# A change to a kernel

A Trainium2 kernel in raw Bass. Each change is traced through the code before it is run; then its result is given, and at the end why.

## The inputs

From the reference program:

~~~python
kernel_name = 'mk_sandwich_d1_jaxref_r8_baf5f8'
~~~

The reference program's inputs, by name, type and shape:

~~~text
L0_attn_x: float32 [4, 1024, 128]
L0_attn_w_qkv: float32 [384, 128]
L0_attn_w_out: float32 [128, 128]
L0_attn_sorf_signs: float32 [16, 4, 3, 64]
L0_attn_sorf_scales: float32 [16, 4, 64]
L0_ffn_gate_w: float32 [8, 128]
L0_ffn_gate_b: float32 [8]
L0_ffn_w1: float32 [8, 128, 512]
L0_ffn_b1: float32 [8, 512]
L0_ffn_w2: float32 [8, 512, 128]
L0_ffn_b2: float32 [8, 128]
~~~

## The kernel

This version passes the check below. Parts that the changes do not touch are left out, as marked.

~~~python
from contextlib import ExitStack
import numpy as np
import concourse.bass as bass
from concourse import mybir
F32 = mybir.dt.float32
F16 = mybir.dt.float16
I32 = mybir.dt.int32
U32 = mybir.dt.uint32
ALU = mybir.AluOpType
ACT = mybir.ActivationFunctionType
AX = mybir.AxisListType
P = 128
NC, L, E = 4, 1024, 128
NT = L // P
CH = 4
NH, D, M = 16, 8, 32
HG = P // M
NG = NH // HG
W = HG * (D + 1)
SP_ = 64
HALF = D // 2
NX, HID = 8, 512
HC = HID // P
N = NC * L
TT = N // P
NB = (2 * N + NX * (P - 1)) // P
LN_EPS = 1e-5
DEN_EPS = 1e-6
UN = 4
def bc(ap, axis, n):
    shape = list(ap.shape)
    shape.insert(axis, n)
    return ap.unsqueeze(axis).to_broadcast(shape)
def sandwich_kernel(nc, x, wqk, wv, wo, sgn1, sgn2, sgn3, scl, gate_w, gate_b, w1, b1, w2, b2,
                    had, hadp, hmask, smask, cost, sint, out):
    x_d = x.rearrange("(t p) e -> p t e", p=P)
    out_d = out.rearrange("(t p) e -> p t e", p=P)
    xn_d = nc.dram_tensor("xn_rows", (N, 2 * E), F16, kind="Internal").ap()
    y_d = nc.dram_tensor("y_rows", (2 * N + UN * P, E), F32, kind="Internal").ap()
    xn_v = xn_d.rearrange("(t p) e -> p t e", p=P)
    y_v = y_d[0:2 * N, :].rearrange("(t p) e -> p t e", p=P)
    with ExitStack() as ctx:
        def sb(name, shape, dt=F32):
            return ctx.enter_context(nc.sbuf_tensor(name, shape, dt))
        def sem(name):
            return ctx.enter_context(nc.semaphore(name))
        bank = [ctx.enter_context(nc.psum_tensor(f"bank{i}", [P, 512], F32)) for i in range(8)]
        T_BANK, V_BANK, Z_BANK, S_BANK = bank[0], bank[1], bank[2], bank[3]
        QK_BANK, PHI_BANK = bank[4:6], bank[6:8]
        x_sb = sb("x_sb", [P, TT, E])
        x2_sb = x_sb
# ... lines 52 to 57 left out
        cos_sb, sin_sb = sb("cos_sb", [P, NT, E]), sb("sin_sb", [P, NT, 2 * E])
        sorf = sb("sorf", [P, NH, M])
        mhalf = sb("mhalf", [P, CH])
        carrier = sb("carrier", [P, 3])
        sm_sb = sb("sm_sb", [P, W])
        had_sb, hadp_sb = sb("had_sb", [SP_, SP_]), sb("hadp_sb", [SP_, P])
        s1_sb, s2_sb, s3_sb = sb("s1_sb", [SP_, P]), sb("s2_sb", [SP_, NH]), sb("s3_sb", [SP_, NH])
# ... lines 65 to 70 left out
        xn = sb("xn", [P, NT, E])
        xT = sb("xT", [P, L])
        rc, rs_ = sb("rc", [P, 2, 512]), sb("rs_", [P, 2, 512])
        rot = sb("rot", [P, NT, 2 * E])
# ... lines 75 to 86 left out
        zst, zmv = sb("zst", [P, 2, CH, 6]), sb("zmv", [P, 2, CH, 2])
        zvp, zr = sb("zvp", [P, 2, CH]), sb("zr", [P, 2, CH])
        z_sb = sb("z_sb", [P, 2, CH, E])
# ... lines 90 to 95 left out
        w2s = sb("w2s", [P, NX, HC, 2, E], F16)
# ... lines 97 to 102 left out
        rows = kphi[:, :, :].rearrange("p t f -> p (t f)")
# ... lines 104 to 109 left out
        gates = sb("gates", [P, 2, TT])
# ... lines 111 to 113 left out
        count, nblk, bend, ones8 = (sb(n, [P, NX]) for n in ("count", "nblk", "bend", "ones8"))
# ... lines 115 to 124 left out
        idx = sb("idx", [P, 2, NB], U32)
        gat_i, sca_i = sb("gat_i", [P, UN], U32), sb("sca_i", [P, UN], U32)
        taken = [0]
        def carve(a, b, dt=F32):
            words = a * b * (1 if dt == F32 else 2) // (1 if dt == F32 else 4)
            flat = qphi[:, :, :].rearrange("p g l -> p (g l)")[:, taken[0]:taken[0] + words]
            taken[0] += words
            return (flat if dt == F32 else flat.bitcast(dt)).rearrange("p (a b) -> p a b", a=a)
        xg, xgT = carve(UN, 2 * E, F16), carve(2, 2 * E, F16)
        hid_h, hid_l = carve(2, HID, F16), carve(2, HID, F16)
        y_part, y_sb = carve(2, E), carve(UN, E)
        XG_BANK, H_BANK, Y_BANK = bank[0:2], bank[4:6], bank[6:8]
        IDX_BANK, RANK_BANK, TOTAL_BANK = bank[2], bank[4], bank[5]
        y1 = xn[:, :, :].rearrange("p (q t) e -> p q t e", q=2)
        y2 = xT[:, :].rearrange("p (q t e) -> p q t e", q=2, e=E)
        o_sb = rot[:, 0:CH, :].rearrange("p t f -> p (t f)").rearrange("p (q t e) -> p q t e", q=2, e=E)
        s = {k: sem(k) for k in (
            "route_const", "sm_sub", "sm_exp", "masks", "ranked", "hot_ready", "hot_used", "idx_done",
            "idx_ready", "eb_ready", "gi_ready", "si_ready", "xg_done", "xg_copied", "h_done", "hi_ready",
            "lo_ready", "y_done", "yp_ready", "y_ready", "w_ready", "u_done", "f_var", "f_rstd", "f_norm",
            "o_ready", "g_land0", "g_land1", "g_land2", "g_land3", "s_land0", "s_land1", "s_land2", "s_land3",
            "y_ld0", "g_carried", "s_carried", "y_ld1", "o_st0", "o_st1",
            "x_first", "x_rest", "ld_set", "ld_proj", "ld_cos", "ld_sin", "ld_gate", "ld_w0", "ld_w1",
            "ld_b", "pool_const", "dve_done", "act_own", "pool_own", "h_split", "l_split",
            "b_zero", "b_ready", "t2_done", "t3_done", "u_ready", "sorf_ready",
# ... lines 150 to 155 left out
        S = type("Sems", (), s)
        block = ctx.enter_context(nc.Block())
        def drive(step):
            step(-1, False, False, True)
            step(0, False, True, True)
            return step
        @block.sync
        def _(sp):
            sp.dma_start(x_sb[:, 0:NT, :], x_d[:, 0:NT, :]).then_inc(S.x_first, 16)
            sp.dma_start(wqk_sb[:, :], wqk).then_inc(S.ld_proj, 16)
            sp.dma_start(wv_sb[:, :], wv).then_inc(S.ld_proj, 16)
            for dst, src in ((had_sb[:, :], had), (hadp_sb[:, :], hadp), (s2_sb[:, :], sgn2),
                             (s3_sb[:, :], sgn3), (s1_sb[:, :], sgn1.to_broadcast([SP_, P])),
                             (hm_sb[:, :], hmask), (scl_sb[:, :], scl.to_broadcast([P, NH * M]))):
                sp.dma_start(dst, src).then_inc(S.ld_set, 16)
            for q in range(2):
                sp.dma_start(cos_sb[:, CH * q:CH * q + CH, :], cost[:, CH * q:CH * q + CH, :])\
                    .then_inc(S.ld_cos, 16)
                sp.dma_start(sin_sb[:, :, q * E:(q + 1) * E], sint).then_inc(S.ld_sin, 16)
            sp.dma_start(x_sb[:, NT:, :], x_d[:, NT:, :]).then_inc(S.x_rest, 16)
            for dst, src in ((wo_sb[:, :], wo), (sm_sb[:, :], smask), (gw_sb[:, :], gate_w),
                             (gb_sb[:, :], gate_b.to_broadcast([P, NX]))):
                sp.dma_start(dst, src).then_inc(S.ld_gate, 16)
            for half in range(2):
                sp.dma_start(b1_sb[32 * half:32 * half + NX * HC, :],
                             b1.rearrange("e (c m) -> (e c) m", m=P)).then_inc(S.ld_b, 16)
            sp.wait_ge(S.b_zero, 1)
            for half in range(2):
                sp.dma_start(b2_sb[32 * half:32 * half + NX, :], b2).then_inc(S.ld_b, 16)
            for k in range(2 * NX):
                e, second = k // 2, k % 2
                if k >= 2:
                    sp.wait_ge(S.l_split, k - 1)
                src = w2[e].rearrange("(c p) o -> p c o", p=P) if second else w1[e]
                dst = stage[:, k % 2, :]
                dst = dst.rearrange("p (c o) -> p c o", c=HC) if second else dst
                sp.dma_start(dst, src).then_inc(S.ld_w1 if second else S.ld_w0, 16)
            def store(c, h):
                sp.wait_ge(S.hl_ready, 2 * c + h + 1)
                sp.dma_start(xn_v[:, bass.ds(NT * c + CH * h, CH), :], hl[:, h, :, :])\
                    .then_inc(S.hl_st1 if h else S.hl_st0, 16)
            def step(c, prev, cur, nxt):
                if prev:
                    store(c - 1, 1)
                if cur:
                    store(c, 0)
# ... lines 202 to 205 left out
            step(NC, True, False, False)
            for i in range(UN):
                sp.wait_ge(s[f"s_land{i}"], 16 * ((NB - i + UN - 1) // UN))
            chunks = TT // CH
            def load(k, i):
                for half, dst in enumerate((y1, y2)):
                    sp.dma_start(dst[:, i, :, :], y_v[:, bass.ds(TT * half + CH * (k + i), CH), :])\
                        .then_inc(s[f"y_ld{i}"], 16)
            def put(k, i):
                sp.wait_ge(S.o_ready, k + i + 1)
                sp.dma_start(out_d[:, bass.ds(CH * (k + i), CH), :], o_sb[:, i, :, :]).then_inc(s[f"o_st{i}"], 16)
            load(0, 0)
            load(0, 1)
            with sp.Fori(0, chunks // 2 - 1) as pair:
                k = 2 * pair
                for i in range(2):
                    put(k, i)
                    load(k + 2, i)
            put(chunks - 2, 0)
            put(chunks - 2, 1)
            for i in range(2):
                sp.wait_ge(s[f"o_st{i}"], 16 * chunks // 2)
        @block.gpsimd
        def _(pool):
            own = [0]
            def settle(ins):
                ins.then_inc(S.pool_own, 1)
                own[0] += 1
                pool.wait_ge(S.pool_own, own[0])
# ... lines 235 to 239 left out
            def route_constants():
# ... lines 241 to 262 left out
                ins.then_inc(S.route_const, 1)
            def power(src, dst, h, have, value, done):
                pool.wait_ge(have, value)
                pool.tensor_tensor(dst[:, h, :], src[:, h, :], mhalf[:, :], ALU.pow).then_inc(done, 1)
            def add_rotated(c, p):
                pool.wait_ge(S.rope_read, 4 * c + p + 1)
                pool.tensor_tensor(
                    rot[:, 2 * p:2 * p + 2, :].rearrange("p t f -> p (t f)"),
                    rc[:, p % 2, :], rs_[:, p % 2, :], ALU.add).then_inc(S.rot_ready, 1)
            def add_x(c, h):
                pool.wait_ge(S.z_read, 2 * c + h + 1)
                pool.tensor_tensor(x2_sb[:, bass.ds(NT * c + CH * h, CH), :],
                                   x_sb[:, bass.ds(NT * c + CH * h, CH), :], z_sb[:, h, :, :],
                                   ALU.add).then_inc(S.x2_ready, 1)
            def scale_v(c, h):
                pool.wait_ge(S.e_ready, 2 * c + h + 1)
                pool.wait_ge(S.v_copied, 2 * c + h + 1)
                ts = slice(CH * h, CH * h + CH)
                pool.tensor_tensor(
                    vext[:, ts, :].rearrange("p t (h d) -> p (t h) d", d=D + 1)[:, :, 0:D],
                    v_sb[:, ts, :].rearrange("p t (h d) -> p (t h) d", d=D),
                    bc(ek[:, ts, :].rearrange("p t h -> p (t h)"), 2, D),
                    ALU.mult).then_inc(S.vext_ready, 1)
            def finish_add(k):
                pool.wait_ge(S.f_norm, k + 1)
                if k >= 2:
                    pool.wait_ge(s[f"o_st{k % 2}"], 16 * (k // 2))
                pool.tensor_tensor(o_sb[:, k % 2, :, :], x2_sb[:, CH * k:CH * k + CH, :],
                                   z_sb[:, k % 2, :, :], ALU.add).then_inc(S.o_ready, 1)
            def step(c, prev, cur, nxt):
                if prev:
                    power(zvp, zr, 1, S.z_var, 2 * c, S.z_rstd)
                if nxt:
                    for h in range(2):
                        power(vpe, rstd, h, S.ln1_var, 2 * c + 3 + h, S.ln1_rstd)
                if prev:
                    add_x(c - 1, 1)
                    power(yvp, yr, 1, S.y_var, 2 * c, S.y_rstd)
                if nxt:
                    add_rotated(c + 1, 0)
                    add_rotated(c + 1, 1)
                if cur:
                    power(zvp, zr, 0, S.z_var, 2 * c + 1, S.z_rstd)
                if nxt:
                    add_rotated(c + 1, 2)
                    add_rotated(c + 1, 3)
                if cur:
                    add_x(c, 0)
                    power(yvp, yr, 0, S.y_var, 2 * c + 1, S.y_rstd)
                if nxt:
                    scale_v(c + 1, 0)
                    scale_v(c + 1, 1)
# ... lines 315 to 330 left out
            step(NC, True, False, False)
            for q in (S.hl_st0, S.hl_st1):
                pool.wait_ge(q, 16 * NC)
            def carry(b, col, carried):
                if not (isinstance(b, int) and b == 0):
                    pool.wait_ge(carried, b)
                pool.tensor_tensor(carrier[0:1, col:col + 1], mhalf[0:1, 0:1], mhalf[0:1, 0:1], ALU.add)\
                    .then_inc(carried, 1)
            def gather(b, i):
                if not (isinstance(b, int) and b < UN):
                    pool.wait_ge(S.xg_done, b - UN + 1)
                pool.wait_ge(S.gi_ready, b + 1)
                carry(b, 1, S.g_carried)
                pool.indirect_dma_start(
                    out=xg[:, i, :], out_offset=None, in_=xn_d,
                    in_offset=bass.IndirectOffsetOnAxis(ap=gat_i[:, i:i + 1], axis=0))\
                    .then_inc(s[f"g_land{i}"], 16)
            def scatter(b, i):
                pool.wait_ge(S.y_ready, b + 1)
                carry(b, 2, S.s_carried)
                pool.indirect_dma_start(
                    out=y_d, out_offset=bass.IndirectOffsetOnAxis(ap=sca_i[:, i:i + 1], axis=0),
                    in_=y_sb[:, i, :], in_offset=None).then_inc(s[f"s_land{i}"], 16)
            def block_step(n, i):
                if not (isinstance(n, int) and n >= NB):
                    gather(n, i)
                if not (isinstance(n, int) and n < 3):
                    scatter(n - 3, (i - 3) % UN)
            rounds(pool, block_step, 0, NB + 3, 3)
            for k in range(TT // CH):
                pool.wait_ge(S.f_var, k + 1)
                pool.tensor_tensor(zr[:, k % 2, :], zvp[:, k % 2, :], mhalf[:, :], ALU.pow).then_inc(S.f_rstd, 1)
                if k:
                    finish_add(k - 1)
            finish_add(TT // CH - 1)
        @block.scalar
        def _(act):
            def split(k):
                e, second = k // 2, k % 2
                act.wait_ge(S.ld_w1 if second else S.ld_w0, 16 * (e + 1))
                src = stage[:, k % 2, :]
                if second:
                    act.activation(w2s[:, e, :, 0, :], src.rearrange("p (c o) -> p c o", c=HC),
                                   ACT.Copy).then_inc(S.h_split, 1)
                else:
                    act.activation(w1h[:, e, :], src, ACT.Copy).then_inc(S.h_split, 1)
            def copy(src, dst, have, value, done):
                act.wait_ge(have, value)
                act.activation(dst, src, ACT.Copy).then_inc(done, 1)
            def features_k(c, t):
                act.wait_ge(S.pk_done, NT * c + t + 1)
                act.activation(kphi[:, t, :], PHI_BANK[t % 2][:, :], ACT.Exp).then_inc(S.ek_done, 1)
            def features_q(c, j):
                act.wait_ge(S.pq_done, 2 * NG * c + j + 1)
                h, g = j // NG, j % NG
                act.activation(qphi[:, g, 512 * h:512 * h + 512], PHI_BANK[j % 2][:, :],
                               ACT.Exp).then_inc(S.eq_done, 1)
            def square(c, p):
                act.wait_ge(S.rot_ready, 4 * c + p + 1)
                if p >= 2:
                    act.wait_ge(S.nrm_ready, 4 * c + p - 1)
                else:
                    if not (isinstance(c, int) and c == 0):
                        act.wait_ge(S.nrm_ready, 4 * c + p - 1)
                act.activation(sq[:, p % 2, :], rot[:, 2 * p:2 * p + 2, :].rearrange("p t f -> p (t f)"),
                               ACT.Square).then_inc(S.sq_done, 1)
            def factors(c, h):
                act.wait_ge(S.nrm_ready, 4 * c + 2 * h + 2)
                ts = slice(CH * h, CH * h + CH)
                act.activation(eq_all[:, bass.ds(NT * c + CH * h, CH), :], nrm[:, ts, 0, :], ACT.Exp, scale=-0.5)
                act.activation(vext[:, ts, :].rearrange("p t (h d) -> p t h d", d=D + 1)[:, :, :, D],
                               nrm[:, ts, 1, :], ACT.Exp, scale=-0.5)
                act.activation(ek[:, ts, :], nrm[:, ts, 1, :], ACT.Exp, scale=-0.5).then_inc(S.e_ready, 1)
            def copy_rot(c, h):
                copy(V_BANK[:, :], qT[:, 512 * h:512 * h + 512], S.rt_done, 4 * c + 2 * h + 1, S.rt_copied)
                copy(T_BANK[:, :], kT[:, 512 * h:512 * h + 512], S.rt_done, 4 * c + 2 * h + 2, S.rt_copied)
            def step(c, prev, cur, nxt):
                if cur:
                    for t in range(6):
                        features_k(c, t)
                if prev:
                    copy(T_BANK[:, :], x2T[:, 0, :], S.x2t_done, 2 * c - 1, S.x2t_copied)
                if cur:
                    features_k(c, 6)
                    features_k(c, 7)
                    features_q(c, 0)
                    features_q(c, 1)
                if prev:
                    copy(T_BANK[:, :], x2T[:, 1, :], S.x2t_done, 2 * c, S.x2t_copied)
                if cur:
                    for j in range(2, 2 * NG):
                        features_q(c, j)
                if nxt:
                    copy(T_BANK[:, :], xT[:, 0:512], S.xt_done, 2 * c + 3, S.xt_copied)
                    copy(V_BANK[:, :], xT[:, 512:1024], S.xt_done, 2 * c + 4, S.xt_copied)
                    copy(V_BANK[:, :], v_sb[:, 0:CH, :].rearrange("p t f -> p (t f)"),
                         S.v_done, 2 * c + 3, S.v_copied)
                    square(c + 1, 0)
                    square(c + 1, 1)
                if cur:
                    copy(T_BANK[:, :], attT[:, 0, :], S.at_done, 2 * c + 1, S.at_copied)
                if nxt:
                    copy(V_BANK[:, :], v_sb[:, CH:, :].rearrange("p t f -> p (t f)"),
                         S.v_done, 2 * c + 4, S.v_copied)
                if cur:
                    copy(T_BANK[:, :], attT[:, 1, :], S.at_done, 2 * c + 2, S.at_copied)
                if nxt:
                    square(c + 1, 2)
                    square(c + 1, 3)
                    copy_rot(c + 1, 0)
                    factors(c + 1, 0)
                    copy_rot(c + 1, 1)
                    factors(c + 1, 1)
# ... lines 444 to 450 left out
            step(NC, True, False, False)
            act.wait_ge(S.sm_sub, 1)
            act.activation(expo, prob, ACT.Exp).then_inc(S.sm_exp, 1)
            def block_step(n, i):
                if not (isinstance(n, int) and (n < 1 or n > NB)):
                    act.wait_ge(S.h_done, n)
                    act.activation(hid_h[:, (i - 1) % 2, :], H_BANK[(i - 1) % 2][:, :], ACT.Relu)\
                        .then_inc(S.hi_ready, 1)
                if not (isinstance(n, int) and n < 2):
                    act.wait_ge(S.y_done, n - 1)
                    act.activation(y_part[:, i % 2, :], Y_BANK[i % 2][:, E:2 * E], ACT.Copy)\
                        .then_inc(S.yp_ready, 1)
            rounds(act, block_step, 0, NB + 2, 2)
            for k in range(TT // CH):
                act.wait_ge(s[f"y_ld{k % 2}"], 32 * (k // 2 + 1))
                for t in range(CH):
                    ins = act.activation(y1[:, k % 2, t, :], y1[:, k % 2, t, :], ACT.Copy,
                                         scale=gates[:, 0, CH * k + t:CH * k + t + 1])
                ins.then_inc(S.u_done, 1)
        @block.tensor
        def _(pe):
            pe.wait_ge(S.pool_const, 1)
            def transposes(dst, tiles, done):
                for i, src in enumerate(tiles):
                    ins = pe.transpose(dst[:, P * i:P * i + P], src, ident[:, :])
                ins.then_inc(done, 1)
            def x_transposes(c, h):
                pe.wait_ge(S.xn_ready, 2 * c + h + 1)
                transposes(V_BANK if h else T_BANK, [xn[:, CH * h + t, :] for t in range(CH)], S.xt_done)
# ... lines 480 to 495 left out
            def rot_transposes(c, h, k):
                transposes(T_BANK if k else V_BANK,
                           [rot[:, CH * h + t, E * k:E * k + E] for t in range(CH)], S.rt_done)
            def phi_k(c, t):
                pe.matmul(PHI_BANK[t % 2][:, :], kT[:, P * t:P * t + P],
                          sorf[:, :, :].rearrange("p h m -> p (h m)"), start=True, stop=True).then_inc(S.pk_done, 1)
            def sums(c, t):
                pe.wait_ge(S.ek_done, NT * c + t + 1)
                if t % CH == 0:
                    pe.wait_ge(S.vext_ready, 2 * c + t // CH + 1)
                if t == 0 and not (isinstance(c, int) and c == 0):
                    pe.wait_ge(S.s_ready, c)
                for g in range(NG):
                    ins = pe.matmul(S_BANK[:, W * g:W * g + W], kphi[:, t, P * g:P * g + P],
                                    vext[:, t, W * g:W * g + W], start=(t == 0 and g == 0), stop=(t == NT - 1),
                                    skip_group_check=True)
                if t == NT - 1:
                    ins.then_inc(S.s_done, 1)
            def phi_q(c, j):
                if j < 2:
                    pe.wait_ge(S.ek_done, NT * c + NT - 1 + j)
                else:
                    pe.wait_ge(S.eq_done, 2 * NG * c + j - 1)
                h, g = j // NG, j % NG
                pe.matmul(PHI_BANK[j % 2][:, :], sorf[:, HG * g:HG * g + HG, :].rearrange("p h m -> p (h m)"),
                          qT[:, 512 * h:512 * h + 512], start=True, stop=True).then_inc(S.pq_done, 1)
# ... lines 522 to 535 left out
            def att_transposes(c, h):
                pe.wait_ge(S.nu_read, 4 * c + 2 * h + 2)
                transposes(T_BANK, [att[:, CH * h + t, :] for t in range(CH)], S.at_done)
            def out_project(c, h):
                pe.wait_ge(S.at_copied, 2 * c + h + 1)
                for t in range(CH):
                    ins = pe.matmul(Z_BANK[:, E * t:E * t + E], attT[:, h, P * t:P * t + P], wo_sb[:, :],
                                    start=True, stop=True)
                ins.then_inc(S.z_done, 1)
            def x2_transposes(c, h):
                pe.wait_ge(S.xn2_ready, 2 * c + h + 1)
                transposes(T_BANK, [xn2[:, h, t, :] for t in range(CH)], S.x2t_done)
            def logits(c, h):
                pe.wait_ge(S.x2t_copied, 2 * c + h + 1)
                for t in range(CH):
                    ins = pe.matmul(Z_BANK[:, NX * t:NX * t + NX], x2T[:, h, P * t:P * t + P], gw_sb[:, :],
                                    start=True, stop=True)
                ins.then_inc(S.lg_done, 1)
# ... lines 554 to 647 left out
            def place(j, i, first):
                pe.wait_ge(S.hot_ready, j + i + 1)
                pe.matmul(IDX_BANK[:, 0:2 * NB], hot_r[:, i, :], hot_b[:, i, :], start=first, stop=False,
                          skip_group_check=True).then_inc(S.hot_used, 1)
# ... lines 652 to 657 left out
            def gather_transposes(b, i):
                q = i % 2
                pe.wait_ge(s[f"g_land{i}"], landed(b, i))
                if not (isinstance(b, int) and b < 2):
                    pe.wait_ge(S.xg_copied, b - 1)
                dst = XG_BANK[q][:, 0:E].bitcast(F16)
                for k in range(2):
                    ins = pe.transpose(dst[:, E * k:E * k + E], xg[:, i, E * k:E * k + E], ident16[:, :])
                ins.then_inc(S.xg_done, 1)
            def hidden(b, q, e):
                pe.wait_ge(S.xg_copied, b + 1)
# ... lines 669 to 681 left out
            def output(b, q, e):
                pe.wait_ge(S.lo_ready, b + 1)
                if not (isinstance(b, int) and b < 2):
                    pe.wait_ge(S.y_ready, b - 1)
                dst = Y_BANK[q]
                for c in range(HC):
# ... lines 688 to 696 left out
            expert_of = {}
            def block_step(n, i):
                if not (isinstance(n, int) and n >= NB):
                    gather_transposes(n, i)
                if not (isinstance(n, int) and (n < 1 or n > NB)):
                    hidden(n - 1, (i - 1) % 2, expert_of[i - 1])
                if not (isinstance(n, int) and n < 2):
                    output(n - 2, i % 2, expert_of[i - 2])
            def experts_from(n, count):
                _, values = nc.values_load_multi_w_load_instructions(
                    ebi[0:1, bass.ds(n, count)], engines=(pe.engine,), min_val=0, max_val=NX - 1)
                return values
            def expert_round(n, count, first):
                for k, v in enumerate(experts_from(n, min(count + 1, NB + 2 - n) if isinstance(n, int) else count + 1)):
                    expert_of[first - 2 + k] = v
            rounds(pe, block_step, 0, NB + 2, 2, expert_round)
        @block.vector
        def _(dve):
            done = [0]
            base = [0]
            def mark(ins):
                ins.then_inc(S.dve_done, 1)
                done[0] += 1
            def settle():
                dve.wait_ge(S.dve_done, base[0] + done[0])
            def statistics(tiles, st, m, v, h, ready):
                for t, src in enumerate(tiles):
                    ins = dve.bn_stats(st[:, h, t, :], src)
                mark(ins)
                settle()
                dve.tensor_copy(carrier[:, 0:1], mhalf[:, 0:1])
                for t in range(CH):
                    ins = dve.bn_aggr(m[:, h, t, :], st[:, h, t, :])
                mark(ins)
                settle()
                dve.tensor_scalar(v[:, h, :], m[:, h, :, 1], LN_EPS, None, ALU.add).then_inc(ready, 1)
            def normalise(dst, src, m, r, h, finished):
                for t in range(CH):
                    ins = dve.tensor_scalar(dst[t], src[t], m[:, h, t, 0:1], r[:, h, t:t + 1],
                                            ALU.subtract, ALU.mult)
                ins.then_inc(finished, 1)
            def x_tiles(c, h):
                return [x_sb[:, bass.ds(NT * c + CH * h + t, 1), :].rearrange("p o e -> p (o e)")
                        for t in range(CH)]
# ... lines 741 to 757 left out
            def squares(c, p):
                dve.wait_ge(S.sq_done, 4 * c + p + 1)
                dve.tensor_reduce(
                    nrm[:, 2 * p:2 * p + 2, :, :].rearrange("p t a h -> p (t a) h"),
                    sq[:, p % 2, :].rearrange("p (a s h i) -> p a h s i", a=4, s=2, i=HALF),
                    AX.XY, ALU.add).then_inc(S.nrm_ready, 1)
            def mask_sums(c):
                dve.wait_ge(S.s_done, c + 1)
                dve.tensor_tensor(s_sb[:, :].rearrange("p (g w) -> p g w", g=NG),
                                  S_BANK[:, 0:NG * W].rearrange("p (g w) -> p g w", g=NG),
                                  bc(sm_sb[:, :], 1, NG), ALU.mult).then_inc(S.s_ready, 1)
# ... lines 769 to 787 left out
            def z_tiles():
                return [Z_BANK[:, E * t:E * t + E] for t in range(CH)]
            def z_statistics(c, h):
                dve.wait_ge(S.z_done, 2 * c + h + 1)
                statistics(z_tiles(), zst, zmv, zvp, h, S.z_var)
            def z_normalise(c, h):
                dve.wait_ge(S.z_rstd, 2 * c + h + 1)
                normalise([z_sb[:, h, t, :] for t in range(CH)], z_tiles(), zmv, zr, h, S.z_read)
            def x2_tiles(c, h):
                return [x2_sb[:, bass.ds(NT * c + CH * h + t, 1), :].rearrange("p o e -> p (o e)")
                        for t in range(CH)]
            def y_statistics(c, h):
                dve.wait_ge(S.x2_ready, 2 * c + h + 1)
                statistics(x2_tiles(c, h), yst, ymv, yvp, h, S.y_var)
            def y_normalise(c, h):
                dve.wait_ge(S.y_rstd, 2 * c + h + 1)
                normalise([xn2[:, h, t, :] for t in range(CH)], x2_tiles(c, h), ymv, yr, h, S.xn2_ready)
                dve.wait_ge(S.xn2_ready, 2 * c + h + 1)
                if not (isinstance(c, int) and c == 0):
                    dve.wait_ge(S.hl_st1 if h else S.hl_st0, 16 * c)
                mark(dve.tensor_copy(hl[:, h, :, 0:E], xn2[:, h, :, :]))
                settle()
                dve.tensor_tensor(hl[:, h, :, E:2 * E], xn2[:, h, :, :], hl[:, h, :, 0:E],
                                  ALU.subtract).then_inc(S.hl_ready, 1)
            def read_logits(c, h):
                dve.wait_ge(S.lg_done, 2 * c + h + 1)
                dve.tensor_tensor(logit[:, bass.ds(NT * c + CH * h, CH), :],
                                  Z_BANK[:, 0:NX * CH].rearrange("p (t e) -> p t e", e=NX),
                                  bc(gb_sb[:, :], 1, CH), ALU.add).then_inc(S.lg_read, 1)
            def step(c, prev, cur, nxt):
                if prev:
                    z_statistics(c - 1, 1)
                if nxt:
                    for h in range(2):
                        statistics(x_tiles(c + 1, h), bst, mv, vpe, h, S.ln1_var)
                if prev:
                    z_normalise(c - 1, 1)
                if nxt:
                    for h in range(2):
                        dve.wait_ge(S.ln1_rstd, 2 * c + 3 + h)
                        normalise([xn[:, CH * h + t, :] for t in range(CH)], x_tiles(c + 1, h), mv, rstd, h,
                                  S.xn_ready)
                if prev:
                    y_statistics(c - 1, 1)
                    y_normalise(c - 1, 1)
                    read_logits(c - 1, 0)
                if cur:
                    mask_sums(c)
                if prev:
                    read_logits(c - 1, 1)
                if cur:
                    divide(c, 0)
                    divide(c, 1)
                if nxt:
                    rope(c + 1, 0)
                    rope(c + 1, 1)
                if cur:
                    divide(c, 2)
                    divide(c, 3)
                    z_statistics(c, 0)
                if nxt:
                    squares(c + 1, 0)
                    squares(c + 1, 1)
                    rope(c + 1, 2)
                if cur:
                    z_normalise(c, 0)
                if nxt:
                    rope(c + 1, 3)
                    squares(c + 1, 2)
                    squares(c + 1, 3)
                if cur:
                    y_statistics(c, 0)
                    y_normalise(c, 0)
# ... lines 861 to 871 left out
            def by_head(ap):
                return ap.rearrange("k (s h i) -> k s h i", s=2, i=HALF)
# ... lines 874 to 910 left out
            def link(ins):
                mark(ins)
                settle()
# ... lines 914 to 927 left out
            def choose(src, gate, one, k):
                link(dve.tensor_reduce(gates[:, gate, :], src, AX.X, ALU.max))
                link(dve.tensor_tensor(tokens(hit), src, bc(gates[:, gate, :], 2, NX), ALU.is_equal))
                link(dve.tensor_tensor(tokens(cand), tokens(hit), bc(tie[:, :], 1, TT), ALU.mult))
                link(dve.tensor_reduce(red[:, 3 + k, :], tokens(cand), AX.X, ALU.max))
                link(dve.tensor_tensor(tokens(one), tokens(cand), bc(red[:, 3 + k, :], 2, NX), ALU.is_equal))
# ... lines 934 to 961 left out
            def hot(j, i, reuse):
                if reuse:
                    dve.wait_ge(S.hot_used, j + i + 1 - UN)
                at = bass.ds(j + i, 1)
                dve.tensor_scalar(hot_r[:, i, :], iota_r[:, :], row[:, at], None, ALU.is_equal)
                dve.tensor_scalar(hot_b[:, i, 0:NB], iota_b[:, :], blk[:, at], part1[:, :],
                                  ALU.is_equal, ALU.mult)
                dve.tensor_scalar(hot_b[:, i, NB:2 * NB], iota_b[:, :], blk[:, at], jtab[:, at],
                                  ALU.is_equal, ALU.mult).then_inc(S.hot_ready, 1)
            for i in range(UN):
                hot(0, i, False)
# ... lines 973 to 988 left out
            def block_step(n, i):
                q = i % 2
                if not (isinstance(n, int) and n >= NB):
                    dve.wait_ge(S.xg_done, n + 1)
                    dve.tensor_copy(xgT[:, q, :], XG_BANK[q][:, 0:E].bitcast(F16)).then_inc(S.xg_copied, 1)
                    if not (isinstance(n, int) and n >= NB - AHEAD):
                        next_rows(n + AHEAD, (i + AHEAD) % UN)
                if not (isinstance(n, int) and (n < 1 or n > NB)):
                    dve.wait_ge(S.hi_ready, n)
                    dve.scalar_tensor_tensor(out=hid_l[:, 1 - q, :], in0=H_BANK[1 - q][:, :], scalar=0.0,
                                             in1=hid_h[:, 1 - q, :], op0=ALU.max, op1=ALU.subtract)\
                        .then_inc(S.lo_ready, 1)
                if not (isinstance(n, int) and n < 2):
                    dve.wait_ge(S.yp_ready, n - 1)
                    k = (i - 2) % UN
                    if not (isinstance(n, int) and n < UN + 2):
                        dve.wait_ge(s[f"s_land{k}"], scattered(n - 2, k))
                    dve.tensor_copy(sca_i[:, k:k + 1], idx[:, 1, bass.ds(n - 2, 1)])
                    dve.tensor_tensor(y_sb[:, k, :], Y_BANK[q][:, 0:E], y_part[:, q, :], ALU.add)\
                        .then_inc(S.y_ready, 1)
            def next_rows(b, i):
                if not (isinstance(b, int) and b < UN):
                    dve.wait_ge(s[f"g_land{i}"], scattered(b, i))
                dve.tensor_copy(gat_i[:, i:i + 1], idx[:, 0, bass.ds(b, 1)]).then_inc(S.gi_ready, 1)
            for b in range(AHEAD):
                next_rows(b, b)
            rounds(dve, block_step, 0, NB + 2, 2)
            for k in range(TT // CH):
                q = k % 2
                dve.wait_ge(S.u_done, k + 1)
                for t in range(CH):
                    ins = dve.scalar_tensor_tensor(out=y2[:, q, t, :], in0=y2[:, q, t, :],
                                                   scalar=gates[:, 1, CH * k + t:CH * k + t + 1],
                                                   in1=y1[:, q, t, :], op0=ALU.mult, op1=ALU.add)
                link(ins)
                tiles = [y2[:, q, t, :] for t in range(CH)]
                statistics(tiles, zst, zmv, zvp, q, S.f_var)
                dve.wait_ge(S.f_rstd, k + 1)
                if k >= 2:
                    dve.wait_ge(S.o_ready, k - 1)
                normalise([z_sb[:, q, t, :] for t in range(CH)], tiles, zmv, zr, q, S.f_norm)
MARKS = 30
AHEAD = 3
def rounds(engine, step, first, end, straight, before=None):
    n = first
    head = -(-max(straight, AHEAD) // UN) * UN
    loops = (NB - AHEAD - head) // UN
    for start in range(first, head, UN):
        if before:
            before(start, UN, 0)
        for i in range(UN):
            step(start + i, i)
    with engine.Fori(head // UN, head // UN + loops) as k:
        m = UN * k
        if before:
            before(m, UN, 0)
        for i in range(UN):
            step(m + i, i)
    for start in range(head + UN * loops, end, UN):
        count = min(UN, end - start)
        if before:
            before(start, count, 0)
        for i in range(count):
            step(start + i, i)
def landed(b, i):
    return (b - i) * (16 // UN) + 16
def scattered(b, i):
    return (b - i) * (16 // UN)
def _constants():
# ... lines 1058 to 1060 left out
    rows = np.arange(P)
    half, head, i = rows // (P // 2), rows // HALF % NH, rows % HALF
# ... lines 1063 to 1068 left out
    cost = np.tile(cos, (1, P // HALF))
    sint = np.concatenate([np.tile(-sin, (1, NH)), np.tile(sin, (1, NH))], axis=1)
    def tiles(a):
        return np.ascontiguousarray(a.reshape(NT, P, P).transpose(1, 0, 2).astype(np.float32))
    return dict(had=had, hadp=hadp, hmask=hmask, smask=smask, cost=tiles(cost), sint=tiles(sint))
def kernel(L0_attn_x, L0_attn_w_qkv, L0_attn_w_out, L0_attn_sorf_signs, L0_attn_sorf_scales,
# ... lines 1075 to 1091 left out
    args = [nc.dram_tensor(k, v.shape, mybir.dt.from_np(v.dtype), kind="ExternalInput").ap()
            for k, v in named.items()]
    out = nc.dram_tensor("out", (N, E), F32, kind="ExternalOutput").ap()
# ... lines 1095 to 1098 left out
~~~

## The check

Each version is built for the chip and then run in the instruction-level simulator with its race detector on. The run must end, and the outputs must be finite and agree with the reference within bounds. A version can fail by a data race, a semaphore race, a deadlock, NaN or inf, wrong values, a read of memory that it has not written, or a refusal by the build. The simulator fills memory that was never written with NaN and refuses most reads of bytes that still belong to an earlier tile.

## Change 1, to the kernel above

~~~diff
--- before.py
+++ after.py
@@ -26,6 +26,7 @@
 NB = (2 * N + NX * (P - 1)) // P
 LN_EPS = 1e-5
 DEN_EPS = 1e-6
+CHUNKS = TT // CH
 UN = 4
 def bc(ap, axis, n):
     shape = list(ap.shape)
@@ -58,7 +59,7 @@
         cos_sb, sin_sb = sb("cos_sb", [P, NT, E]), sb("sin_sb", [P, NT, 2 * E])
         sorf = sb("sorf", [P, NH, M])
         mhalf = sb("mhalf", [P, CH])
-        carrier = sb("carrier", [P, 3])
+        carrier = sb("carrier", [P, 2])
         sm_sb = sb("sm_sb", [P, W])
         had_sb, hadp_sb = sb("had_sb", [SP_, SP_]), sb("hadp_sb", [SP_, P])
         s1_sb, s2_sb, s3_sb = sb("s1_sb", [SP_, P]), sb("s2_sb", [SP_, NH]), sb("s3_sb", [SP_, NH])
@@ -135,15 +136,16 @@
         y_part, y_sb = carve(2, E), carve(UN, E)
         XG_BANK, H_BANK, Y_BANK = bank[0:2], bank[4:6], bank[6:8]
         IDX_BANK, RANK_BANK, TOTAL_BANK = bank[2], bank[4], bank[5]
-        y1 = xn[:, :, :].rearrange("p (q t) e -> p q t e", q=2)
-        y2 = xT[:, :].rearrange("p (q t e) -> p q t e", q=2, e=E)
-        o_sb = rot[:, 0:CH, :].rearrange("p t f -> p (t f)").rearrange("p (q t e) -> p q t e", q=2, e=E)
+        y1 = rows.rearrange("p (t e) -> p t e", e=E)
+        y2 = w2s[:, :, :, :, :].rearrange("p x c h e -> p (x c h e)").bitcast(F32)\
+            .rearrange("p (t e) -> p t e", e=E)
+        zb = sb("zb", [P, 2, CH])
         s = {k: sem(k) for k in (
             "route_const", "sm_sub", "sm_exp", "masks", "ranked", "hot_ready", "hot_used", "idx_done",
             "idx_ready", "eb_ready", "gi_ready", "si_ready", "xg_done", "xg_copied", "h_done", "hi_ready",
             "lo_ready", "y_done", "yp_ready", "y_ready", "w_ready", "u_done", "f_var", "f_rstd", "f_norm",
             "o_ready", "g_land0", "g_land1", "g_land2", "g_land3", "s_land0", "s_land1", "s_land2", "s_land3",
-            "y_ld0", "g_carried", "s_carried", "y_ld1", "o_st0", "o_st1",
+            "y_ld", "carried", "f_bias", "o_st",
             "x_first", "x_rest", "ld_set", "ld_proj", "ld_cos", "ld_sin", "ld_gate", "ld_w0", "ld_w1",
             "ld_b", "pool_const", "dve_done", "act_own", "pool_own", "h_split", "l_split",
             "b_zero", "b_ready", "t2_done", "t3_done", "u_ready", "sorf_ready",
@@ -206,25 +208,16 @@
             step(NC, True, False, False)
             for i in range(UN):
                 sp.wait_ge(s[f"s_land{i}"], 16 * ((NB - i + UN - 1) // UN))
-            chunks = TT // CH
-            def load(k, i):
+            def load(k):
                 for half, dst in enumerate((y1, y2)):
-                    sp.dma_start(dst[:, i, :, :], y_v[:, bass.ds(TT * half + CH * (k + i), CH), :])\
-                        .then_inc(s[f"y_ld{i}"], 16)
-            def put(k, i):
-                sp.wait_ge(S.o_ready, k + i + 1)
-                sp.dma_start(out_d[:, bass.ds(CH * (k + i), CH), :], o_sb[:, i, :, :]).then_inc(s[f"o_st{i}"], 16)
-            load(0, 0)
-            load(0, 1)
-            with sp.Fori(0, chunks // 2 - 1) as pair:
-                k = 2 * pair
-                for i in range(2):
-                    put(k, i)
-                    load(k + 2, i)
-            put(chunks - 2, 0)
-            put(chunks - 2, 1)
-            for i in range(2):
-                sp.wait_ge(s[f"o_st{i}"], 16 * chunks // 2)
+                    sp.dma_start(dst[:, bass.ds(CH * k, CH), :], y_v[:, bass.ds(TT * half + CH * k, CH), :])\
+                        .then_inc(S.y_ld, 16)
+            with sp.Fori(0, CHUNKS) as k:
+                load(k)
+            with sp.Fori(0, CHUNKS) as k:
+                sp.wait_ge(S.o_ready, k + 1)
+                sp.dma_start(out_d[:, bass.ds(CH * k, CH), :], y2[:, bass.ds(CH * k, CH), :]).then_inc(S.o_st, 16)
+            sp.wait_ge(S.o_st, 16 * CHUNKS)
         @block.gpsimd
         def _(pool):
             own = [0]
@@ -283,12 +276,6 @@
                     v_sb[:, ts, :].rearrange("p t (h d) -> p (t h) d", d=D),
                     bc(ek[:, ts, :].rearrange("p t h -> p (t h)"), 2, D),
                     ALU.mult).then_inc(S.vext_ready, 1)
-            def finish_add(k):
-                pool.wait_ge(S.f_norm, k + 1)
-                if k >= 2:
-                    pool.wait_ge(s[f"o_st{k % 2}"], 16 * (k // 2))
-                pool.tensor_tensor(o_sb[:, k % 2, :, :], x2_sb[:, CH * k:CH * k + CH, :],
-                                   z_sb[:, k % 2, :, :], ALU.add).then_inc(S.o_ready, 1)
             def step(c, prev, cur, nxt):
                 if prev:
                     power(zvp, zr, 1, S.z_var, 2 * c, S.z_rstd)
@@ -331,38 +318,43 @@
             step(NC, True, False, False)
             for q in (S.hl_st0, S.hl_st1):
                 pool.wait_ge(q, 16 * NC)
-            def carry(b, col, carried):
-                if not (isinstance(b, int) and b == 0):
-                    pool.wait_ge(carried, b)
-                pool.tensor_tensor(carrier[0:1, col:col + 1], mhalf[0:1, 0:1], mhalf[0:1, 0:1], ALU.add)\
-                    .then_inc(carried, 1)
-            def gather(b, i):
-                if not (isinstance(b, int) and b < UN):
-                    pool.wait_ge(S.xg_done, b - UN + 1)
-                pool.wait_ge(S.gi_ready, b + 1)
-                carry(b, 1, S.g_carried)
-                pool.indirect_dma_start(
-                    out=xg[:, i, :], out_offset=None, in_=xn_d,
-                    in_offset=bass.IndirectOffsetOnAxis(ap=gat_i[:, i:i + 1], axis=0))\
-                    .then_inc(s[f"g_land{i}"], 16)
-            def scatter(b, i):
-                pool.wait_ge(S.y_ready, b + 1)
-                carry(b, 2, S.s_carried)
-                pool.indirect_dma_start(
-                    out=y_d, out_offset=bass.IndirectOffsetOnAxis(ap=sca_i[:, i:i + 1], axis=0),
-                    in_=y_sb[:, i, :], in_offset=None).then_inc(s[f"s_land{i}"], 16)
             def block_step(n, i):
-                if not (isinstance(n, int) and n >= NB):
-                    gather(n, i)
-                if not (isinstance(n, int) and n < 3):
-                    scatter(n - 3, (i - 3) % UN)
-            rounds(pool, block_step, 0, NB + 3, 3)
-            for k in range(TT // CH):
+                gathers = not (isinstance(n, int) and n >= NB)
+                scatters = not (isinstance(n, int) and n < LAG)
+                if gathers:
+                    pool.wait_ge(S.gi_ready, n + 1)
+                if scatters:
+                    pool.wait_ge(S.y_ready, n - LAG + 1)
+                if not (isinstance(n, int) and n == 0):
+                    pool.wait_ge(S.carried, n)
+                pool.tensor_tensor(carrier[0:1, 1:2], mhalf[0:1, 0:1], mhalf[0:1, 0:1], ALU.add)\
+                    .then_inc(S.carried, 1)
+                if gathers:
+                    pool.indirect_dma_start(
+                        out=xg[:, i, :], out_offset=None, in_=xn_d,
+                        in_offset=bass.IndirectOffsetOnAxis(ap=gat_i[:, i:i + 1], axis=0))\
+                        .then_inc(s[f"g_land{i}"], 16)
+                if scatters:
+                    k = (i - LAG) % UN
+                    pool.indirect_dma_start(
+                        out=y_d, out_offset=bass.IndirectOffsetOnAxis(ap=sca_i[:, k:k + 1], axis=0),
+                        in_=y_sb[:, k, :], in_offset=None).then_inc(s[f"s_land{k}"], 16)
+            rounds(pool, block_step, NB + LAG, 2 * UN)
+            def power_f(k, q):
                 pool.wait_ge(S.f_var, k + 1)
-                pool.tensor_tensor(zr[:, k % 2, :], zvp[:, k % 2, :], mhalf[:, :], ALU.pow).then_inc(S.f_rstd, 1)
-                if k:
-                    finish_add(k - 1)
-            finish_add(TT // CH - 1)
+                pool.tensor_tensor(zr[:, q, :], zvp[:, q, :], mhalf[:, :], ALU.pow).then_inc(S.f_rstd, 1)
+            def add_x2(k):
+                pool.wait_ge(S.f_norm, k + 1)
+                ts = bass.ds(CH * k, CH)
+                pool.tensor_tensor(y2[:, ts, :], x2_sb[:, ts, :], y1[:, ts, :], ALU.add).then_inc(S.o_ready, 1)
+            power_f(0, 0)
+            power_f(1, 1)
+            with pool.Fori(0, CHUNKS // 2 - 1) as pair:
+                for q in range(2):
+                    add_x2(2 * pair + q)
+                    power_f(2 * pair + 2 + q, q)
+            for q in range(2):
+                add_x2(CHUNKS - 2 + q)
         @block.scalar
         def _(act):
             def split(k):
@@ -460,13 +452,28 @@
                     act.wait_ge(S.y_done, n - 1)
                     act.activation(y_part[:, i % 2, :], Y_BANK[i % 2][:, E:2 * E], ACT.Copy)\
                         .then_inc(S.yp_ready, 1)
-            rounds(act, block_step, 0, NB + 2, 2)
-            for k in range(TT // CH):
-                act.wait_ge(s[f"y_ld{k % 2}"], 32 * (k // 2 + 1))
+            rounds(act, block_step, NB + 2, UN)
+            def weigh(k):
+                act.wait_ge(S.y_ld, 32 * (k + 1))
                 for t in range(CH):
-                    ins = act.activation(y1[:, k % 2, t, :], y1[:, k % 2, t, :], ACT.Copy,
-                                         scale=gates[:, 0, CH * k + t:CH * k + t + 1])
+                    at = bass.ds(CH * k + t, 1)
+                    ins = act.activation(tile(y1, at), tile(y1, at), ACT.Copy, scale=gates[:, 0, at])
                 ins.then_inc(S.u_done, 1)
+            def normalise(k, q):
+                act.wait_ge(S.f_bias, k + 1)
+                for t in range(CH):
+                    at = bass.ds(CH * k + t, 1)
+                    ins = act.activation(tile(y1, at), tile(y2, at), ACT.Identity, scale=zr[:, q, t:t + 1],
+                                         bias=zb[:, q, t:t + 1])
+                ins.then_inc(S.f_norm, 1)
+            weigh(0)
+            weigh(1)
+            with act.Fori(0, CHUNKS // 2 - 1) as pair:
+                for q in range(2):
+                    weigh(2 * pair + 2 + q)
+                    normalise(2 * pair + q, q)
+            for q in range(2):
+                normalise(CHUNKS - 2 + q, q)
         @block.tensor
         def _(pe):
             pe.wait_ge(S.pool_const, 1)
@@ -706,10 +713,11 @@
                 _, values = nc.values_load_multi_w_load_instructions(
                     ebi[0:1, bass.ds(n, count)], engines=(pe.engine,), min_val=0, max_val=NX - 1)
                 return values
-            def expert_round(n, count, first):
-                for k, v in enumerate(experts_from(n, min(count + 1, NB + 2 - n) if isinstance(n, int) else count + 1)):
-                    expert_of[first - 2 + k] = v
-            rounds(pe, block_step, 0, NB + 2, 2, expert_round)
+            def expert_round(n, count):
+                many = min(count + 1, NB + 2 - n) if isinstance(n, int) else count + 1
+                for k, v in enumerate(experts_from(n, many)):
+                    expert_of[k - 2] = v
+            rounds(pe, block_step, NB + 2, UN, expert_round)
         @block.vector
         def _(dve):
             done = [0]
@@ -991,8 +999,8 @@
                 if not (isinstance(n, int) and n >= NB):
                     dve.wait_ge(S.xg_done, n + 1)
                     dve.tensor_copy(xgT[:, q, :], XG_BANK[q][:, 0:E].bitcast(F16)).then_inc(S.xg_copied, 1)
-                    if not (isinstance(n, int) and n >= NB - AHEAD):
-                        next_rows(n + AHEAD, (i + AHEAD) % UN)
+                    if not (isinstance(n, int) and n >= NB - UN):
+                        next_rows(bass.ds(n + UN, 1), i)
                 if not (isinstance(n, int) and (n < 1 or n > NB)):
                     dve.wait_ge(S.hi_ready, n)
                     dve.scalar_tensor_tensor(out=hid_l[:, 1 - q, :], in0=H_BANK[1 - q][:, :], scalar=0.0,
@@ -1006,48 +1014,62 @@
                     dve.tensor_copy(sca_i[:, k:k + 1], idx[:, 1, bass.ds(n - 2, 1)])
                     dve.tensor_tensor(y_sb[:, k, :], Y_BANK[q][:, 0:E], y_part[:, q, :], ALU.add)\
                         .then_inc(S.y_ready, 1)
-            def next_rows(b, i):
-                if not (isinstance(b, int) and b < UN):
-                    dve.wait_ge(s[f"g_land{i}"], scattered(b, i))
-                dve.tensor_copy(gat_i[:, i:i + 1], idx[:, 0, bass.ds(b, 1)]).then_inc(S.gi_ready, 1)
-            for b in range(AHEAD):
-                next_rows(b, b)
-            rounds(dve, block_step, 0, NB + 2, 2)
-            for k in range(TT // CH):
-                q = k % 2
+            def next_rows(at, i):
+                dve.tensor_copy(gat_i[:, i:i + 1], idx[:, 0, at]).then_inc(S.gi_ready, 1)
+            for b in range(UN):
+                next_rows(slice(b, b + 1), b)
+            rounds(dve, block_step, NB + 2, 2 * UN)
+            def combine(k, q):
                 dve.wait_ge(S.u_done, k + 1)
                 for t in range(CH):
-                    ins = dve.scalar_tensor_tensor(out=y2[:, q, t, :], in0=y2[:, q, t, :],
-                                                   scalar=gates[:, 1, CH * k + t:CH * k + t + 1],
-                                                   in1=y1[:, q, t, :], op0=ALU.mult, op1=ALU.add)
-                link(ins)
-                tiles = [y2[:, q, t, :] for t in range(CH)]
-                statistics(tiles, zst, zmv, zvp, q, S.f_var)
+                    at = bass.ds(CH * k + t, 1)
+                    ins = dve.scalar_tensor_tensor(out=tile(y2, at), in0=tile(y2, at), scalar=gates[:, 1, at],
+                                                   in1=tile(y1, at), op0=ALU.mult, op1=ALU.add)
+                mark(ins)
+                settle()
+                statistics([tile(y2, bass.ds(CH * k + t, 1)) for t in range(CH)], zst, zmv, zvp, q, S.f_var)
+            def shift(k, q):
                 dve.wait_ge(S.f_rstd, k + 1)
-                if k >= 2:
-                    dve.wait_ge(S.o_ready, k - 1)
-                normalise([z_sb[:, q, t, :] for t in range(CH)], tiles, zmv, zr, q, S.f_norm)
+                dve.scalar_tensor_tensor(out=zb[:, q, :], in0=zmv[:, q, :, 0], scalar=-1.0, in1=zr[:, q, :],
+                                         op0=ALU.mult, op1=ALU.mult).then_inc(S.f_bias, 1)
+            def pair_step(k, last=False):
+                for q in range(2):
+                    shift(k + q, q)
+                    if not last:
+                        dve.wait_ge(S.f_norm, k + q + 1)
+                        combine(k + 2 + q, q)
+            for q in range(2):
+                combine(q, q)
+            base[0] += done[0]
+            done[0] = 0
+            start = base[0]
+            with dve.Fori(0, CHUNKS // 2 - 1) as pair:
+                base[0] = start + pair * FINISH_MARKS
+                pair_step(2 * pair)
+                assert done[0] == FINISH_MARKS, done[0]
+            pair_step(CHUNKS - 2, last=True)
 MARKS = 30
-AHEAD = 3
-def rounds(engine, step, first, end, straight, before=None):
-    n = first
-    head = -(-max(straight, AHEAD) // UN) * UN
-    loops = (NB - AHEAD - head) // UN
-    for start in range(first, head, UN):
+FINISH_MARKS = 6
+LAG = 6
+def tile(t, at):
+    return t[:, at, :].rearrange("p o e -> p (o e)")
+def rounds(engine, step, end, head, before=None):
+    loops = (NB - UN) // UN
+    for start in range(0, head, UN):
         if before:
-            before(start, UN, 0)
+            before(start, UN)
         for i in range(UN):
             step(start + i, i)
-    with engine.Fori(head // UN, head // UN + loops) as k:
+    with engine.Fori(head // UN, loops) as k:
         m = UN * k
         if before:
-            before(m, UN, 0)
+            before(m, UN)
         for i in range(UN):
             step(m + i, i)
-    for start in range(head + UN * loops, end, UN):
+    for start in range(UN * loops, end, UN):
         count = min(UN, end - start)
         if before:
-            before(start, count, 0)
+            before(start, count)
         for i in range(count):
             step(start + i, i)
 def landed(b, i):
~~~

### Trace

1. Hunks in order.
- `CHUNKS = TT // CH` = 8, since TT = 4096/128 = 32. `carrier` shrinks to two columns.
- `y1` becomes a view of `rows` (kphi), `y2` an F32 view of `w2s`. `o_sb` goes and `zb` [P,2,4] is added.
- Semaphores: `y_ld0/1` become `y_ld`, `o_st0/1` become `o_st`, `g_carried/s_carried` become `carried`, and `f_bias` is new.
- SP: eight `load(k)` with no wait between them, then eight stores.
- Pool: `finish_add` goes; gather and scatter share one `block_step`, LAG = 6; `power_f` and `add_x2` are added.
- ACT: `weigh` and a new `normalise`. PE: `expert_round` indices.
- DVE: `next_rows` four ahead; `combine`, `shift`, `pair_step`.
- `rounds`: new bounds, AHEAD removed.

2. `rounds`. NB = (8192 + 1016)//128 = 71 and `loops` = 67//4 = 16. With head 4, `Fori(1, 16)` covers steps 4 to 63; with head 8, `Fori(2, 16)` covers 8 to 63. The tail starts at 64. ACT, PE and DVE end at 72, Pool at 76. Each step is run once on each engine.

3. PE experts. `expert_of[k - 2]` has keys -2..2 from five values. Step i reads keys i-1 and i-2, at most 2 and at least -2. At n = 68, `many` = min(5, 5) = 5. At n = 72, `many` = min(2, 1) = 1, and only `expert_of[-2]` is used, since hidden is skipped for n > 71. This holds.

4. Gather reuse. Does losing `wait_ge(S.xg_done, b - UN + 1)` expose `xg`? Pool waits `gi_ready >= n+1`. For n = 4 that is the fifth increment, made by DVE step 0 after `wait_ge(S.xg_done, 1)`. PE made that increment after reading `xg` slot 0, which itself waited for `landed(0,0)` = 16. For n = 40 the increment comes from DVE step 36, after `xg_done >= 37`, equal to the old bound 40-4+1. The last is `next_rows` for row 70 at n = 66, giving 4 + 67 = 71 increments. `gat_i` reuse is covered by the same chain, because gather n-4 has landed before its transpose. The chain closes both questions.

5. Scatter. At n = 6, b = 0 and k = (2-6)%4 = 0, with wait `y_ready >= 1`. At n = 76, b = 70, i = 0 and k = 2 = 70%4. DVE step n waits for scatter n-6 to land before rewriting its slot, and Pool issues that scatter in step n. Can this cycle? Pool step n needs `gi_ready` n+1 and `y_ready` n-5, both from DVE step n-4. No cycle. In-flight scatters use distinct `s_land{k}`, and DVE waits for slot k's earlier total before enabling the next one.

6. `carried`. Step n waits for n, then increments once, so column 1 has ordered writes. The wait for `gi_ready` and for `y_ready` both stand before the two DMAs on Pool. Column 2 has no remaining printed use.

7. Aliases. `w2s` holds 8·4·2·128 = 8192 F16 words, 4096 F32, exactly 32·128. `rows` holds 8·512 = 4096 F32. SP's loads follow the waits on all four `s_land` totals, e.g. i = 0: 16·18. Those scatters follow every expert output, so PE has finished with `w2s`. The unprinted carvings in `rows` are not settled here, though routing precedes the scatters.

8. The final loads. SP runs
`sp.dma_start(dst[:, bass.ds(CH * k, CH), :], ...).then_inc(S.y_ld, 16)`
twice per chunk, for k = 0..7. Nothing waits between the trips, so sixteen DMAs, 256 increments in total, can be in flight on one semaphore. ACT waits `S.y_ld, 32 * (k + 1)`: 32, 64, ... 256. Can 32 be met only by chunk 0's two DMAs? Each is a 128-partition transfer over 16 SDMA engines, each posting its own +1. The Trainium skill's page "DMA: Bandwidth & Descriptors" says that two DMAs in flight sharing a semaphore can meet the earlier threshold through the later DMA's early engine completions, and that completion is not FIFO per issuing engine. If one engine is late with chunk 0 while others have posted for chunk 1, the count reaches 32 with partitions of chunk 0 still missing. Only the last wait, 256, names a full total.

9. Is another line closing step 8? The old form had `y_ld0` and `y_ld1`, and `load(k + 2, i)` followed `put(k, i)`, so each wait equalled all increments then issued on its semaphore. `g_land0..3`, `hl_st0/1` and `ld_w0/ld_w1` keep the same discipline. In the new SP block the `o_ready` waits come only after all loads. Nothing on ACT precedes `weigh(0)` that ties chunk 0 to its own increments. `weigh` then reads and rewrites `y1`, and DVE reads `y2` through `u_done`. The ambiguity stands for k = 0..6.

10. `o_st`. Eight stores share it, but the only wait is `16 * CHUNKS` = 128, the full total. No ambiguity.

11. Finish counters. ACT order is weigh 0, 1, then weigh 2, normalise 0, weigh 3, normalise 1. DVE does combine 0, 1, shift 0, waits `f_norm` 1, then combine 2 (needs `u_done` 3). Pool does power 0, 1, add 0, power 2. Each demand is produced earlier; the straight lines after the last trip end with chunks 6 and 7 and `o_ready` = 8. There is no deadlock.

12. Finish buffers. `zb` slot q is rewritten by shift k+2 only after `f_norm` k+1. `zr` is rewritten after `f_var` k+3, which follows that `f_norm`. `zmv` is settled inside `statistics`. `normalise` writes `y1` after `combine` read it, through `f_bias`; `add_x2` writes `y2` after `f_norm`. Marks per pair are 2·(1+2) = 6 = `FINISH_MARKS`, and `base[0] = start + pair * FINISH_MARKS` matches.

13. Operands. `scale=gates[:, 0, at]` is [P,1]. `zb` gives scale·y − mean·rstd, the right normalisation. Pool touches only SBUF.

14. Weighing. The rewritten block pipeline and the finish chain close. The remaining fault is the shared `y_ld`: thresholds 32 to 224 can be met by increments of different DMAs. That property is present on every schedule, since all loads are issued without waiting. It would be met first as a semaphore race at `act.wait_ge(S.y_ld, 32 * (k + 1))`, with stale reads of `y1`/`y2` as its consequence. The doubt is whether the detector orders DMAs of one queue. The forecast is a semaphore race.

Verdict before the run: it fails with a semaphore race (chance of passing: 20 in 100).

### Result

The version failed with a semaphore race.

~~~text
SemaphoreRace: Activation (I-1124) waits for semaphore $134 y_ld >= 32, which can be met by SP (I-170) (incremented it to 16), SP (I-179) (incremented it to 32) and also by SP (I-170) (incremented it to 80), SP (I-179) (incremented it to 96): on hardware the wait may pass after either.
~~~

## Trying a fix

Step 8 found it. The Activation wait is `weigh(0)`, `y_ld >= 32`; SP's two load sites I-170 and I-179 first give 16 and 32, while their later trip gives 80 and 96, chunk 2's increments. A repair must put each later load on a counter behind the wait before it, without bringing back the small buffers.

~~~diff
--- before.py
+++ after.py
@@ -146,5 +146,5 @@
             "lo_ready", "y_done", "yp_ready", "y_ready", "w_ready", "u_done", "f_var", "f_rstd", "f_norm",
             "o_ready", "g_land0", "g_land1", "g_land2", "g_land3", "s_land0", "s_land1", "s_land2", "s_land3",
-            "y_ld", "carried", "f_bias", "o_st",
+            "y_ld0", "y_ld1", "carried", "f_bias", "o_st",
             "x_first", "x_rest", "ld_set", "ld_proj", "ld_cos", "ld_sin", "ld_gate", "ld_w0", "ld_w1",
             "ld_b", "pool_const", "dve_done", "act_own", "pool_own", "h_split", "l_split",
@@ -209,10 +209,14 @@
             for i in range(UN):
                 sp.wait_ge(s[f"s_land{i}"], 16 * ((NB - i + UN - 1) // UN))
-            def load(k):
+            def load(k, q):
                 for half, dst in enumerate((y1, y2)):
                     sp.dma_start(dst[:, bass.ds(CH * k, CH), :], y_v[:, bass.ds(TT * half + CH * k, CH), :])\
-                        .then_inc(S.y_ld, 16)
-            with sp.Fori(0, CHUNKS) as k:
-                load(k)
+                        .then_inc(s[f"y_ld{q}"], 16)
+            load(0, 0)
+            load(1, 1)
+            with sp.Fori(0, CHUNKS // 2 - 1) as pair:
+                for q in range(2):
+                    sp.wait_ge(S.u_done, 2 * pair + q + 1)
+                    load(2 * pair + 2 + q, q)
             with sp.Fori(0, CHUNKS) as k:
                 sp.wait_ge(S.o_ready, k + 1)
@@ -454,6 +458,6 @@
                         .then_inc(S.yp_ready, 1)
             rounds(act, block_step, NB + 2, UN)
-            def weigh(k):
-                act.wait_ge(S.y_ld, 32 * (k + 1))
+            def weigh(k, q):
+                act.wait_ge(s[f"y_ld{q}"], (k - q) * 16 + 32)
                 for t in range(CH):
                     at = bass.ds(CH * k + t, 1)
@@ -467,9 +471,9 @@
                                          bias=zb[:, q, t:t + 1])
                 ins.then_inc(S.f_norm, 1)
-            weigh(0)
-            weigh(1)
+            weigh(0, 0)
+            weigh(1, 1)
             with act.Fori(0, CHUNKS // 2 - 1) as pair:
                 for q in range(2):
-                    weigh(2 * pair + 2 + q)
+                    weigh(2 * pair + 2 + q, q)
                     normalise(2 * pair + q, q)
             for q in range(2):
~~~

Chunk k + 2 is loaded only after `u_done` reaches k + 1, which ACT posts after its wait for chunk k, so each threshold (32, 64, 96, 128) equals every increment issued on its semaphore. One more semaphore is used, still fewer than the kernel before change 1. `u_done` never depends on a store, so no cycle arises. The remaining risk is a second fault in the finish chain or in the aliases of `rows`, whose unprinted users cannot be checked. Chance of passing: 85 in 100.

The patched version passed the check.

The pass confirms that two semaphores, together with ordering each later load after `u_done`, cure the race. The `u_done` waits alone would not do it on one semaphore, because `load(1, 1)` is issued before the wait for chunk 0. The patched version was not run on a chip. "A repair must put each later load on a counter behind the wait before it" is too strong: one wait for 256 before `weigh(0)`, or one semaphore per chunk, would also do. The patch gives up having all sixteen loads in flight, and `u_done` holds a load longer than the landing of chunk k requires.

## Why change 1 failed

The rule is the one on the Trainium skill's page "DMA: Bandwidth & Descriptors": a DMA's 16 increments come from engines that finish independently, so a later DMA on the same semaphore can fill an earlier threshold. An uncounted increment is safe if it is ordered after the wait or after the counted increments. The first kernel had that order from two semaphores and from `put(k, i)`, whose `o_ready` wait stood before `load(k + 2, i)`. A chip would be harmed too: ACT or DVE could read parts of `y1`/`y2` that have not landed (not run).

The trace in hindsight. Steps 8 and 9 decided it: every threshold but 256 was open, and no line closed it. The recounts of 71 blocks, `Fori` up to 16, 71 `gi_ready` increments and 6 marks per pair hold. The failing run settles the doubt in step 14 for this wait: the detector does not take the increments that these DMAs of one SP queue make on `y_ld` as landing in order. Step 7 left the unprinted views in `rows` open, and took the size of `kphi` from lines not fully printed. The patched version's pass agrees in the simulator with the closed block pipeline and finish chain, and no second fault showed.

To carry over. When per-slot DMA semaphores are merged and the waits between loads are dropped, check at each intermediate threshold that every DMA on that semaphore is counted in the value waited for, or is ordered after the wait or after the increments that it counts.
